# A change to a kernel

A Trainium2 kernel in raw Bass. Each change is traced through the code before it is run; then its result is given, and at the end why.

## The inputs

The reference program's inputs, by name, type and shape:

~~~text
x: float32 [3125, 64]
src: int32 [53125]
dst: int32 [53125]
edge_type_8: int32 [53125]
edge_weight: float32 [53125]
L0_gnn_weight_r: float32 [8, 64, 64]
L1_gnn_W_attn: float32 [64, 128]
L1_gnn_b_attn: float32 [64]
L1_gnn_w_out: float32 [64]
L2_gnn_Wxz: float32 [3, 64, 64]
L2_gnn_bxz: float32 [64]
L2_gnn_Whz: float32 [3, 64, 64]
L2_gnn_bhz: float32 [64]
L2_gnn_Wxr: float32 [3, 64, 64]
L2_gnn_bxr: float32 [64]
L2_gnn_Whr: float32 [3, 64, 64]
L2_gnn_bhr: float32 [64]
L2_gnn_Wxh: float32 [3, 64, 64]
L2_gnn_bxh: float32 [64]
L2_gnn_Whh: float32 [3, 64, 64]
L2_gnn_bhh: float32 [64]
L3_gnn_weight: float32 [64, 64]
L3_gnn_bias: float32 [64]
~~~

## The kernel

This version passes the check below. Parts that the changes do not touch are left out, as marked.

~~~python
from contextlib import ExitStack
import concourse.bass as bass
from concourse import mybir
from concourse.alu_op_type import AluOpType as ALU
F32, I32, BF16, I16 = mybir.dt.float32, mybir.dt.int32, mybir.dt.bfloat16, mybir.dt.int16
ACT = mybir.ActivationFunctionType
AX = mybir.AxisListType
PE_ENGINE = mybir.EngineType.PE
def gnn_kernel(nc, ins, out):
    P = 128
    N, D = ins["x"].shape
    E = ins["src"].shape[0]
    R = ins["L0_gnn_weight_r"].shape[0]
    NB = -(-N // P)
    NFULL = N // P
    NREST = N - NFULL * P
    T = -(-E // P)
    H = 8
    IT = T // (2 * H)
    assert IT * 2 * H == T and N < NB * P
    TC = -(-T // P)
    TL = T - (TC - 1) * P
# ... lines 23 to 31 stand in the diff
    CELLS = NODES * EXT
    DUMP = CELLS + (1 << 14)
    PAIRS = DUMP + T * P
    ZERO_STEPS = NB
    VB = N // P
# ... lines 37 to 42 left out
    MAIN = VB * P // BANK
# ... lines 44 to 46 left out
    GT = 4
    NG = -(-NB // GT)
# ... lines 49 to 57 left out
    with ctx:
        def sb(name, shape, dt=F32):
            return ctx.enter_context(nc.sbuf_tensor(name, shape, dt))
        def ps(name, shape, dt=F32):
            return ctx.enter_context(nc.psum_tensor(name, shape, dt))
        def sem(name):
            return ctx.enter_context(nc.semaphore(name))
        relation_rows = nc.dram_tensor("relation_rows", [NB * P, R * D], F32).ap()
        attention_rows = nc.dram_tensor("attention_rows", [NB * P, 2 * D], F32).ap()
# ... lines 67 to 70 left out
        def carve(mem, at, shape, dt=F32):
            n = 1
            for x in shape:
                n *= x
            words = n // 2 if dt in (BF16, I16) else n
            view = mem[:, at:at + words]
            view = view if dt == F32 else view.bitcast(dt)
# ... lines 78 to 84 stand in the diff
        tile_block, at = carve(big, at, [T])
        tile_ends, at = carve(big, at, [2, T])
        raw_dst, at = carve(big, at, [TC, P], I32)
        raw_src, at = carve(big, at, [TC, P], I32)
        raw_type, at = carve(big, at, [TC, P], I32)
        raw_weight, at = carve(big, at, [TC, P])
        src_hi_i, at = carve(big, at, [TC, P], I32)
        src_lo_i, at = carve(big, at, [TC, P], I32)
# ... lines 93 to 95 left out
        for _ in range(6):
# ... lines 97 to 99 left out
        local_bf, at = carve(big, at, [TC, P], BF16)
        idx_rel, at = carve(big, at, [T], I32)
        col_hi, at = carve(big, at, [T])
        col_lo, at = carve(big, at, [T])
        col_key, at = carve(big, at, [T])
        dump_at, at = carve(big, at, [T])
        dup_right, at = carve(big, at, [T, 7], BF16)
        degree_parts = dup_right[:, :, 0:3]
        w_rel, at = carve(big, at, [R, D])
        assert at <= T * D
        key_ring, eq = [], []
        at = 0
        for h in range(2):
            view, at = carve(big, at, [H * P])
            key_ring.append(view)
            view, at = carve(big, at, [H, P], BF16)
            eq.append(view)
        dup_seen, at = carve(big, at, [T + 2 * H, 4])
# ... lines 118 to 126 stand in the diff
        carried, at = carve(big, at, [EB - VB, NODES], BF16)
        Tx1, at = carve(big, at, [NB, D])
        assert at <= end
        support, at = carve(big, end, [EB, D])
        assert at <= T * D
        idx_src = sb("idx_src", [P, T], I32)
        col_local = sb("col_local", [P, T])
# ... lines 134 to 139 left out
        weight_e = score
# ... lines 141 to 160 left out
        dup_mask = sb("dup_mask", [P, 4])
# ... lines 162 to 165 left out
        ident = sb("ident", [P, P])
# ... lines 167 to 173 stand in the diff
        w_attn = sb("w_attn", [D, 2 * D])
        w_attn_t = sb("w_attn_t", [D, 2, D])
        b_attn = sb("b_attn", [P, D])
# ... lines 177 to 183 left out
        X = sb("X", [P, NB, D])
        Hn = sb("Hn", [P, NB, D])
        stat = [sb(f"stat{i}", [P, NB, 1]) for i in range(6)]
# ... lines 187 to 190 left out
        stage_mem = sb("stage_mem", [P, NB * 2 * D])
        stage = stage_mem[:, :].rearrange("p (b c) -> p b c", b=NB)
        xc, at = carve(stage_mem, 0, [NB, D])
        sq, _ = carve(stage_mem, at, [NB, D])
        shifted, at = carve(stage_mem, 0, [T])
        shift, at = carve(stage_mem, at, [T])
# ... lines 197 to 236 stand in the diff
        h_stack, at = carve(rings, at, [NODES])
        ext_t, _ = carve(rings, at, [BANK])
        ext_rest, at = carve(rings, at + BANK, [EB - VB, D])
# ... lines 240 to 254 stand in the diff
        raw_loaded = sem("raw_loaded")
# ... lines 256 to 274 left out
        mm_taken = [sem(f"mm_taken{k}") for k in range(4)]
        table_staged = sem("table_staged")
        passes = ["rel", "att"]
        table_stored = {k: sem(f"table_stored_{k}") for k in [*passes, "gcn"]}
        idx_copied = {k: sem(f"idx_copied_{k}") for k in passes}
        gathered = {k: [sem(f"gathered_{k}{h}") for h in range(2)] for k in passes}
        FREED = 2 * IT + 2
# ... lines 282 to 299 stand in the diff
        cells_turned = sem("cells_turned")
# ... lines 301 to 315 left out
        Tx1_ready = sem("Tx1_ready")
# ... lines 317 to 328 stand in the diff
        edge_vals_ready = sem("edge_vals_ready")
# ... lines 330 to 337 left out
        gates_done = sem("gates_done")
# ... lines 339 to 345 stand in the diff
        def nodes_of(i):
            if i == MAIN:
# ... lines 348 to 502 left out
        def _(pool):
# ... lines 504 to 516 left out
            pool.memset(zeros[:, :], 0.0).then_inc(consts_ready, 1)
            pool.iota(ext_col[:, :, 0], [[P, TC]], base=N - 1, channel_multiplier=1,
                      allow_small_or_imprecise_dtypes=True).then_inc(consts_ready, 1)
            pool.iota(lane_i[:, :], [[0, 4]], base=0, channel_multiplier=1).then_inc(consts_ready, 1)
            pool.iota(group_at[:, :], [[1, 4]], base=0, channel_multiplier=0).then_inc(consts_ready, 1)
            pool.iota(dump_at, [[P, T]], base=DUMP, channel_multiplier=1,
                      allow_small_or_imprecise_dtypes=True).then_inc(consts_ready, 1)
# ... lines 524 to 542 stand in the diff
                            ).then_inc(gathered[key][h], 16)
            def scatter(first, end):
                for t in range(first, end):
                    done = scattered[t // H % 2]
                    if t % H == 0 and t >= 2 * H:
                        pool.wait_ge(done, 16 * H * (t // (2 * H)))
# ... lines 549 to 561 stand in the diff
            pool.iota(node_at[:, VB * P:NODES], [[1, NODES - VB * P]], base=VB * P, channel_multiplier=0
                      ).then_inc(node_at_ready, 1)
            pool.wait_ge(table_stored["gcn"], 16)
# ... lines 565 to 569 left out
        def _(act):
            def std(k):
                act.wait_ge(var_ready, k + 1)
                act.activation(stat[3][:, :, :], stat[2][:, :, :], ACT.Sqrt).then_inc(std_ready, 1)
            def take_turned(s, to):
                for g in range(NG):
# ... lines 576 to 578 left out
                    act.activation(to[:, g * GT * P:g * GT * P + w], work[n % 2][0:D, 0:w], ACT.Copy
# ... lines 580 to 607 stand in the diff
                               banks[MAIN].rearrange("p (q b c) -> p q b c", q=QUADS, c=32), ACT.Copy).then_inc(ext_t_ready, 1)
            def take_extra(n, half):
                for g in range(NG):
                    w = min(GT, NB - g * GT) * P
                    act.wait_ge(extra_done, n + g + 1)
                    act.activation(h_stack[half * D:(half + 1) * D, g * GT * P:g * GT * P + w],
                                   work[3][half * D:(half + 1) * D, 0:w], ACT.Copy).then_inc(extra_taken, 1)
            def take_banks(k):
                for i in range(0, MAIN + 1, 2):
                    act.wait_ge(sums_done, k * (MAIN - 1) + (i + 1 if i < MAIN else 1))
                    act.activation(nodes_of(i), bank_cells(i), ACT.Copy).then_inc(bank_by_act, 1)
            std(0)
            for g in range(-(-PAIRED // GT)):
                w = min(GT, PAIRED - g * GT) * P
                act.wait_ge(pair_turned, g + 1)
                act.activation(hT_pair[:, g * GT * P:g * GT * P + w], work[g % 2][:, 0:w], ACT.Copy).then_inc(pair_taken, 1)
            for b in range(NB):
# ... lines 625 to 636 stand in the diff
            def attention_step(it, last):
                for h in range(2):
                    act.wait_ge(gathered["att"][h], (it + 1) * (16 * H))
                    if not last:
                        copy_indices(idx_src, it + 1, h, idx_copied["att"])
                    act.activation(edge_rows[:, bass.ds(it * (2 * H) + h * H, H), 0:D], rows2[h][:, :, D:2 * D],
                                   ACT.Copy).then_inc(rows_kept, 1)
                    act.wait_ge(bank_read, it * 2 + h + 3)
                    act.activation(msg[h][:, :, :], msg[h][:, :, :], ACT.Tanh).then_inc(tanh_ready, 1)
            with act.Fori(0, IT - 1) as it:
                attention_step(it, False)
# ... lines 648 to 654 stand in the diff
            take_banks(0)
# ... lines 656 to 668 left out
        def _(pe):
# ... lines 670 to 679 left out
            def clear(bank):
# ... lines 681 to 717 stand in the diff
                              ).then_inc(slot_free[key], 1)
                with pe.Fori(0, IT) as it:
                    for h in range(2):
                        _, at = nc.values_load_multi_w_load_instructions(
                            block_at[0:1, bass.ds(it * (2 * H) + h * H, H)], engines=[PE_ENGINE],
                            min_val=0, max_val=NB - 1,
                            skip_runtime_bounds_check_because="a node's block, below NB")
# ... lines 725 to 738 stand in the diff
                return pe.matmul(bank[half * D:(half + 1) * D, 0:w], rows_, cells, start=False, stop=False,
                                 skip_group_check=True)
# ... lines 741 to 846 left out
            for i in range(2):
                t = pe.transpose(work[3][0:D, i * D:(i + 1) * D], w_attn[:, i * D:(i + 1) * D], ident[0:D, 0:D])
# ... lines 849 to 859 stand in the diff
                    pe.wait_ge(mm_taken[1], g - 1)
                for b in range(g * GT, min((g + 1) * GT, NB)):
                    c = (b - g * GT) * P
# ... lines 863 to 869 stand in the diff
            for c in range(TC):
# ... lines 871 to 881 left out
            for i in range(2):
                for c in range(TC):
                    k = P if c < TC - 1 else TL
                    t = pe.matmul(work[1][0:k, i * TC + c:i * TC + c + 1], carries[0:1, i, c * P:c * P + k],
                                  ident[0:1, 0:1], start=True, stop=True)
            t.then_inc(carries_turned, 1)
            pe.wait_ge(max_ready, 1)
            for c in range(TC):
                k = P if c < TC - 1 else TL
# ... lines 891 to 899 stand in the diff
                turn_extra(6, Tx1, 1, 1 + NG + 1, b)
                g = b - 6 - NG
                if 0 <= g < NG:
                    pe.wait_ge(extra_taken, 1 + NG + 1 + NG + g)
                    for x in range(g * GT, min((g + 1) * GT, NB)):
                        c = (x - g * GT) * P
                        m = pe.matmul(work[3][:, c:c + 2 * D], h_stack[:, x * P:(x + 1) * P],
                                      w_stack[:, :, :].rearrange("d g f -> d (g f)"), start=True, stop=True,
                                      skip_group_check=True)
# ... lines 909 to 959 left out
        def _(dve):
            steps = [0]
            def then(ins):
                steps[0] += 1
                ins.then_inc(vec, 1)
                dve.wait_ge(vec, steps[0])
            def per_node(a):
                return a[:, :, :].to_broadcast([P, NB, D])
            def layernorm(k, sqrt_no):
# ... lines 969 to 973 left out
                dve.tensor_scalar(stat[2][:, :, :], stat[0][:, :, :], 1.0 / D, EPS, ALU.mult, ALU.add).then_inc(var_ready, 1)
                dve.wait_ge(std_ready, sqrt_no)
# ... lines 976 to 987 stand in the diff
                for w in range(2):
                    o = dve.tensor_scalar(onehot_t[h][:, w, :], local_ring[h][:, :], iota_part[:, w:w + 1], None,
# ... lines 990 to 1062 stand in the diff
                then(dve.tensor_tensor(rest, v, three[:, :, 0:1], ALU.subtract))
                then(dve.tensor_copy(three[:, :, 1:2], rest))
                then(dve.tensor_tensor(three[:, :, 2:3], rest, three[:, :, 1:2], ALU.subtract))
            def indices(key, out):
                then(dve.tensor_tensor(key_off, key, dump_at, ALU.subtract))
                then(dve.scalar_tensor_tensor(key_off, seen, 2.0, key_off, ALU.is_lt, ALU.mult))
                dve.tensor_tensor(out[:, :], key_off, dump_at, ALU.add).then_inc(idx_ready, 1)
# ... lines 1070 to 1152 left out
            dve.wait_ge(attn_w_turned, 1)
# ... lines 1154 to 1179 stand in the diff
            dve.tensor_tensor(stat[2][:, :, :], stat[0][:, :, :], stat[4][:, :, :], ALU.add).then_inc(var_ready, 1)
# ... lines 1181 to 1187 left out
            for g in range(NG):
                bs = slice(g * GT, min((g + 1) * GT, NB))
                n = bs.stop - bs.start
# ... lines 1191 to 1202 stand in the diff
            dve.sem_inc(rows_free["att"], 2)
            dve.sem_inc(bank_read, 2)
# ... lines 1205 to 1217 left out
                    dve.sem_inc(rows_free["att"], 1)
# ... lines 1219 to 1257 left out
                    then(dve.tensor_tensor(V[0:rows_, cs, e], V[0:rows_, cs, e], carry_cols[0:rows_, i, cs], ALU.max))
            then(scans())
            dve.tensor_tensor(flat(prefix), flat(prefix), flat(suffix), ALU.max).then_inc(max_ready, 1)
            dve.wait_ge(max_turned, 1)
# ... lines 1262 to 1276 stand in the diff
            dve.tensor_tensor(T_rows, Hn[:, :, :], per_node(dis), ALU.mult).then_inc(rows_scaled, 1)
            then(dve.tensor_tensor(bias_cheb[:, :, :], b_cheb[:, 0, :, :], b_cheb[:, 1, :, :], ALU.add))
# ... lines 1279 to 1286 left out
            for g in range(NG):
                bs = slice(g * GT, min((g + 1) * GT, NB))
# ... lines 1289 to 1349 left out
    shape = inputs["x"].shape
# ... lines 1351 to 1354 left out
~~~

## The check

Each version is built for the chip and then run in the instruction-level simulator with its race detector on. The run must end, and the outputs must be finite and agree with the reference within bounds. A version can fail by a data race, a semaphore race, a deadlock, NaN or inf, wrong values, a read of memory that it has not written, or a refusal by the build. The simulator fills memory that was never written with NaN and refuses most reads of bytes that still belong to an earlier tile.

## Change 1, to the kernel above

~~~diff
--- before.py
+++ after.py
@@ -23,9 +23,8 @@
     EFULL = E // P
     EREST = E - EFULL * P
     BANK = 512
-    ACC_BANKS = -(-(NB + 1) * D // BANK)
-    COUNTS = ACC_BANKS * BANK - 4 * (NB + 1)
-    assert COUNTS >= (NB + 1) * D
+    D1 = D + 1
+    PER_BANK = BANK // D1
     EB = -(-(N + T - 1) // P)
     EXT = EB * P
     NODES = NB * P
@@ -78,7 +77,7 @@
             if len(shape) == 2:
                 view = view.rearrange("p (a b) -> p a b", a=shape[0])
             return view, at + words
-        big = sb("big", [P, T * D])
+        big = sb("big", [P, T * D1])
         edge_rows = big[:, :].rearrange("p (t c) -> p t c", t=T)
         relation_stage, at = carve(big, 0, [NB, R * D])
         hT_pair, at = carve(big, at, [PAIRED * P])
@@ -118,9 +117,7 @@
         seen, at = carve(big, at, [T])
         key_off, at = carve(big, at, [T])
         assert at <= NB * R * D
-        pd, _ = carve(big, NB * R * D, [NB, D])
-        pd_rest, _ = carve(big, NB * R * D + NB * D, [NB, D])
-        hT_att, _ = carve(big, NB * R * D + 2 * NB * D, [NODES])
+        hT_att, _ = carve(big, NB * R * D, [NODES])
         hT_att = hT_att[0:D]
         slot_mem, at = carve(big, 0, [SLOTS, SLOT])
         turned_cells, end = carve(big, at, [TURNS, SLOT])
@@ -167,7 +164,6 @@
         iota_wide, _ = carve(big, 0, [2 * P])
         iota_row = sb("iota_row", [P, NB + 1])
         iota_bf = sb("iota_bf", [P, 2 * P], BF16)
-        ones_bf = sb("ones_bf", [P, 1], BF16)
         iota_part = sb("iota_part", [P, NB])
         zeros = sb("zeros", [P, BANK], BF16)
         fold_ident = sb("fold_ident", [P, D])
@@ -197,40 +193,39 @@
         expo, at = carve(stage_mem, at, [T])
         carry_f, at = carve(stage_mem, at, [2, T])
         carry_b, at = carve(stage_mem, at, [2, T])
-        count_parts, _ = carve(stage_mem, 3 * T, [T, 3], BF16)
-        weight_rest, _ = carve(stage_mem, 5 * T, [T, 1])
         degree_rest, _ = carve(stage_mem, 0, [T, 1])
         assert at <= NB * 2 * D
         carries = sb("carries", [1, 2, T])
         carry_cols = sb("carry_cols", [P, 2, TC])
         idx_ring = [sb(f"idx_ring{h}", [P, H], I32) for h in range(2)]
-        HOT, ROW, PART = H * (P + P // 2 + 2 * NB), H * 2 * D, H * 3 * D // 2
-        RINGS = 2 * (HOT + ROW + PART + 2 * H * D)
+        HOT, ROW = H * (2 * P + P // 2 + 2 * NB), H * 2 * D
+        RINGS = 2 * (HOT + ROW + 2 * H * D)
         rings = sb("rings", [P, RINGS])
         hot_ring = [rings[:, h * HOT:(h + 1) * HOT] for h in range(2)]
         row_ring = [rings[:, 2 * HOT + h * ROW:2 * HOT + (h + 1) * ROW] for h in range(2)]
-        part_ring = [rings[:, 2 * (HOT + ROW) + h * PART:2 * (HOT + ROW) + (h + 1) * PART] for h in range(2)]
         rows2 = [carve(row_ring[h], 0, [H, 2 * D])[0] for h in range(2)]
-        rows = [carve(row_ring[h], 0, [H, D])[0] for h in range(2)]
+        rows = [rows2[h][:, :, 0:D1] for h in range(2)]
         msg = [carve(rings, RINGS - (h + 1) * H * D, [H, D])[0] for h in range(2)]
         rest = [carve(rings, RINGS - (h + 3) * H * D, [H, D])[0] for h in range(2)]
-        parts = [carve(part_ring[h], 0, [H, 3 * D], BF16)[0] for h in range(2)]
         onehot, onehot_lo, onehot_hi, hi_parts = [], [], [], []
         onehot_t, local_ring = [], []
         for h in range(2):
             at = 0
-            for kept, shape in ((onehot, [H, 2 * P]), (onehot_lo, [H, P]), (onehot_hi, [H, NB]), (hi_parts, [H, 3 * NB])):
+            view, at = carve(hot_ring[h], at, [H, 2 * P])
+            onehot.append(view)
+            for kept, shape in ((onehot_lo, [H, P]), (onehot_hi, [H, NB]), (hi_parts, [H, 3 * NB])):
                 view, at = carve(hot_ring[h], at, shape, BF16)
                 kept.append(view)
             view, at = carve(hot_ring[h], 0, [H * P], BF16)
             local_ring.append(view)
-            view, at = carve(hot_ring[h], at, [2, H * P], BF16)
+            view, at = carve(hot_ring[h], at, [2, H * P])
             onehot_t.append(view)
+            assert at <= HOT
         V, at = carve(hot_ring[0], 0, [TC, P])
         prefix, at = carve(hot_ring[0], at, [TC, P])
         suffix, at = carve(hot_ring[1], 0, [TC, P])
-        attend_mem = sb("attend_mem", [P, (NB + 1) * 3 * D // 2])
-        attend_dst, _ = carve(attend_mem, 0, [NB + 1, 3 * D], BF16)
+        attend_mem = sb("attend_mem", [P, (NB + 1) * D])
+        attend_dst, _ = carve(attend_mem, 0, [NB + 1, D])
         T_rows, _ = carve(attend_mem, 0, [NB, D])
         sums_t, at = carve(rings, 0, [NODES])
         node_at, _ = carve(rings, 0, [NODES], I16)
@@ -240,15 +235,14 @@
         ext_parts, at = carve(rings, at, [EB - VB, 3 * D], BF16)
         assert at <= RINGS
         above = sb("above", [P, 1])
-        acc = ps("acc", [P, ACC_BANKS * BANK])
-        work = [ps(f"work{i}", [P, BANK]) for i in range(4)]
-        banks = [acc[:, i * BANK:(i + 1) * BANK] for i in range(ACC_BANKS)] + [w[:, :] for w in work]
-        assert ACC_BANKS == 4 and MAIN == 6
-        def rows_in(bank):
-            return bank[:, :].rearrange("p (t d) -> p t d", t=H)
-        msg_agg = [rows_in(work[h]) for h in range(2)]
-        rest_in = {"rel": [rows_in(work[1])] * 2, "agg": [rows_in(work[2 + h]) for h in range(2)]}
-        table_banks = [*banks[0:ACC_BANKS], *banks[ACC_BANKS + 2:]]
+        acc = ps("acc", [P, 8 * BANK])
+        banks = [acc[:, i * BANK:(i + 1) * BANK] for i in range(8)]
+        work = banks[4:8]
+        assert MAIN == 6 and (NB + 1) * P <= (MAIN + 1) * BANK and (NB + 1) % GT * P + 3 * NB <= BANK
+        node_sums = acc[0:D1]
+        degree_bank, dup_bank = work[2], work[3]
+        degree_at = (NB + 1) * P - MAIN * BANK
+        table_banks = [*banks[0:4], *banks[6:8]]
         raw_cleared = sem("raw_cleared")
         x_cleared = sem("x_cleared")
         consts_ready = sem("consts_ready")
@@ -282,18 +276,17 @@
         sum_passes = ["rel", "agg"]
         slot_free = {k: sem(f"slot_free_{k}") for k in [*sum_passes, "att"]}
         onehot_ready = {k: sem(f"onehot_ready_{k}") for k in [*sum_passes, "att"]}
-        msg_ready = {k: sem(f"msg_ready_{k}") for k in sum_passes}
-        part1_ready = {k: sem(f"part1_ready_{k}") for k in sum_passes}
-        rest_ready = {k: sem(f"rest_ready_{k}") for k in sum_passes}
-        part2_ready = {k: sem(f"part2_ready_{k}") for k in sum_passes}
         rows_free = {k: sem(f"rows_free_{k}") for k in passes}
         sums_taken = {k: sem(f"sums_taken_{k}") for k in sum_passes}
+        dups_read = sem("dups_read")
+        sums_by_act = sem("sums_by_act")
+        sums_by_dve = sem("sums_by_dve")
+        nodes_turned = sem("nodes_turned")
         keys_stored = sem("keys_stored")
         keys_here = [sem(f"keys_here{h}") for h in range(2)]
         keys_read = sem("keys_read")
         ext_loaded = sem("ext_loaded")
         ext_cleared = sem("ext_cleared")
-        dups_taken = sem("dups_taken")
         idx_ready = sem("idx_ready")
         zeroed = sem("zeroed")
         scattered = [sem(f"scattered{h}") for h in range(2)]
@@ -317,12 +310,12 @@
         last_done = sem("last_done")
         support_here = sem("support_here")
         local_here = [sem(f"local_here{h}") for h in range(2)]
-        pd_ready = sem("pd_ready")
         bank_read = sem("bank_read")
         tanh_ready = sem("tanh_ready")
         rows_kept = sem("rows_kept")
         prod_ready = sem("prod_ready")
         hi_ready = sem("hi_ready")
+        ones_ready = sem("ones_ready")
         scores_ready = sem("scores_ready")
         shifted_ready = sem("shifted_ready")
         scores_turned = sem("scores_turned")
@@ -339,7 +332,7 @@
         vec = sem("vec")
         out_stored = sem("out_stored")
         RAW_LOADS = 4 * 3 + 5
-        CONSTS = 14
+        CONSTS = 13
         PASS_SLOTS = VSLOTS + NB
         EXT_LOADS = EB - VB + 1
         block = ctx.enter_context(nc.Block())
@@ -524,19 +517,19 @@
             pool.wait_ge(consts_ready, 8)
             pool.affine_select(out=ident[:, :], in_=ident[:, :], compare_op=ALU.not_equal, fill=1.0,
                                base=0, pattern=[[-1, P]], channel_multiplier=1).then_inc(consts_ready, 1)
-            pool.memset(ones_bf[:, :], 1.0).then_inc(consts_ready, 1)
             pool.tensor_copy(iota_row[:, :], iota_wide[:, 0:NB + 1]).then_inc(consts_ready, 1)
             pool.tensor_copy(iota_bf[:, :], iota_wide).then_inc(consts_ready, 1)
             pool.memset(attend_dst[:, NB, :], 0.0).then_inc(consts_ready, 1)
             pool.memset(same_flags[:, TC * P:TC * P + 1], 0.0).then_inc(consts_ready, 1)
-            def gather(key, table, ring, width, stores):
+            def gather(key, table, ring, width, stores, shares):
                 pool.wait_ge(table_stored[key], 16 * stores)
                 with pool.Fori(0, IT) as it:
                     for h in range(2):
-                        pool.wait_ge(rows_free[key], it * 2 + h + 1)
                         pool.wait_ge(idx_copied[key], it * 2 + h + 1)
-                        pool.nop(nofuse=True)
                         for u in range(H):
+                            if u % (H // shares) == 0:
+                                pool.wait_ge(rows_free[key], it * (2 * shares) + (h * shares + u * shares // H + 1))
+                                pool.nop(nofuse=True)
                             pool.indirect_dma_start(
                                 ring[h][:, u, 0:width], None, table,
                                 bass.IndirectOffsetOnAxis(ap=idx_ring[h][:, u:u + 1], axis=0),
@@ -549,13 +542,14 @@
                     pool.indirect_dma_start(pairs_by_src, bass.IndirectOffsetOnAxis(ap=idx_by_src[:, t:t + 1], axis=0),
                                             pair_val[:, t:t + 1], None).then_inc(done, 16)
             pair_val = dup_val[:, 2 * H:]
-            gather("rel", relation_rows.rearrange("n (r f) -> (n r) f", r=R), rows, D, 5)
+            pool.wait_ge(ones_ready, 2)
+            gather("rel", relation_rows.rearrange("n (r f) -> (n r) f", r=R), rows, D, 5, 2)
             pool.wait_ge(zeroed, 16 * ZERO_STEPS)
             pool.wait_ge(idx_ready, 1)
             scatter(0, EARLY)
-            gather("att", attention_rows, rows2, 2 * D, 1)
+            gather("att", attention_rows, rows2, 2 * D, 1, 1)
             scatter(EARLY, T)
-            pool.wait_ge(slot_free["agg"], FREED)
+            pool.wait_ge(nodes_turned, 2)
             for k in range(SPANS - 1):
                 pool.iota(node_at[:, k * SPAN_CELLS:(k + 1) * SPAN_CELLS], [[32, QUADS], [P, SPAN], [1, 32]],
                           base=k * SPAN_CELLS, channel_multiplier=0).then_inc(node_at_ready, 1)
@@ -580,28 +574,18 @@
                                    ).then_inc(turn_taken, 1)
             def copy_indices(index, it, h, sem):
                 act.activation(idx_ring[h][:, :], index[:, bass.ds(it * (2 * H) + h * H, H)], ACT.Copy).then_inc(sem, 1)
-            def split_messages(key, index=None):
-                if index is not None:
+            def feed_relations():
+                for h in range(2):
+                    copy_indices(idx_rel, 0, h, idx_copied["rel"])
+                with act.Fori(0, IT - 1) as it:
                     for h in range(2):
-                        copy_indices(index, 0, h, idx_copied[key])
-                def step(it, last):
-                    for h in range(2):
-                        if key == "rel":
-                            act.wait_ge(slot_free[key], it * 2 + h + 1)
-                            source = rows[h]
-                        else:
-                            act.wait_ge(msg_ready[key], it * 2 + h + 1)
-                            source = msg_agg[h]
-                        if index is not None:
-                            act.wait_ge(gathered[key][h], (it + 1) * (16 * H))
-                            if not last:
-                                copy_indices(index, it + 1, h, idx_copied[key])
-                        act.activation(parts[h][:, :, 0:D], source[:, :, :], ACT.Copy).then_inc(part1_ready[key], 1)
-                        act.wait_ge(rest_ready[key], it * 2 + h + 1)
-                        act.activation(parts[h][:, :, D:2 * D], rest_in[key][h], ACT.Copy).then_inc(part2_ready[key], 1)
-                with act.Fori(0, IT - 1) as it:
-                    step(it, False)
-                step(IT - 1, True)
+                        act.wait_ge(gathered["rel"][h], (it + 1) * (16 * H))
+                        copy_indices(idx_rel, it + 1, h, idx_copied["rel"])
+            def take_sums(key):
+                act.wait_ge(slot_free[key], FREED)
+                for i in range(0, MAIN + 1, 2):
+                    w = min(BANK, NODES - i * BANK)
+                    act.activation(sums_t[0:D1, i * BANK:i * BANK + w], banks[i][0:D1, 0:w], ACT.Copy).then_inc(sums_by_act, 1)
             def take_ext(k):
                 act.wait_ge(slot_done, k * PASS_SLOTS + VSLOTS)
                 act.activation(ext_t.rearrange("p (b q c) -> p q b c", q=QUADS, c=32),
@@ -625,12 +609,13 @@
                 act.wait_ge(mm_done[0], b + 1)
                 act.activation(relation_stage[:, b, :], table_banks[b % len(table_banks)], ACT.Copy).then_inc(mm_taken[0], 1)
             act.wait_ge(prep_taken, 1)
-            split_messages("rel", idx_rel)
+            feed_relations()
+            take_sums("rel")
             act.wait_ge(var_ready, 2)
             act.activation(stat[3][:, :, :], stat[2][:, :, :], ACT.Sqrt).then_inc(std_ready, 1)
             std(2)
             take_turned(0, hT_att)
-            act.wait_ge(pd_ready, 1)
+            act.wait_ge(mm_taken[1], NG)
             for h in range(2):
                 copy_indices(idx_src, 0, h, idx_copied["att"])
             act.wait_ge(idx_ready, 1)
@@ -648,7 +633,7 @@
             attention_step(IT - 1, True)
             act.wait_ge(expo_ready, 1)
             act.activation(weight_e[:, :], expo[:, :], ACT.Exp).then_inc(weight_ready, 1)
-            split_messages("agg")
+            take_sums("agg")
             std(3)
             take_ext(0)
             take_extra(1, 0)
@@ -681,37 +666,50 @@
                 return pe.matmul(bank, zeros[:, 0:P], zeros[:, :], start=True, stop=False, skip_group_check=True)
             def clear_sums(key, wait=None):
                 if wait is not None:
-                    pe.wait_ge(wait, 1)
-                for i in range(ACC_BANKS):
+                    pe.wait_ge(wait, 2)
+                for i in range(MAIN + 1):
                     m = clear(banks[i])
-                    if i >= ACC_BANKS - 2:
+                    if i >= MAIN - 1:
                         m.then_inc(slot_free[key], 1)
-            def add_up(key, counted):
+            def add_up(key):
                 with pe.Fori(0, IT) as it:
                     for h in range(2):
                         _, at = nc.values_load_multi_w_load_instructions(
                             block_at[0:1, bass.ds(it * (2 * H) + h * H, H)], engines=[PE_ENGINE], min_val=0, max_val=NB - 1,
                             skip_runtime_bounds_check_because="a node's block, below NB")
-                        pe.wait_ge(onehot_ready[key], it * 2 + h + (2 if key == "rel" else 1))
+                        pe.wait_ge(onehot_ready[key], it * 2 + h + 1)
+                        if key == "rel":
+                            pe.wait_ge(gathered[key][h], (it + 1) * (16 * H))
                         for u in range(H):
-                            there = acc[:, bass.ds(at[u] * D, 2 * D)]
-                            n, what = counted(it, h * H + u)
-                            counts_there = acc[:, bass.ds(at[u] * 3 + COUNTS, 6)]
+                            if key == "rel":
+                                row = rows[h][:, u, :]
+                            else:
+                                row = (edge_rows[:, bass.ds(it * (2 * H) + (h * H + u), 1), :]
+                                       .rearrange("p a c -> p (a c)"))
                             for w in range(2):
-                                hot = onehot[h][:, u, w * P:(w + 1) * P]
-                                for k in range(3):
-                                    m = pe.matmul(there[:, w * D:(w + 1) * D], hot,
-                                                  parts[h][:, u, k * D:(k + 1) * D],
-                                                  start=False, stop=False, skip_group_check=True)
-                                m = pe.matmul(counts_there[:, 3 * w:3 * w + n], hot, what,
+                                m = pe.matmul(node_sums[:, bass.ds(at[u] * P + w * P, P)], row,
+                                              onehot[h][:, u, w * P:(w + 1) * P],
                                               start=False, stop=False, skip_group_check=True)
                             if key == "rel":
-                                m = pe.matmul(work[0][:, 0:3 * NB], onehot_lo[h][:, u, :], hi_parts[h][:, u, :],
-                                              start=False, stop=False, skip_group_check=True)
-                                m = pe.matmul(work[2 + h][:, u * 7:(u + 1) * 7], eq[h][:, u, :],
+                                if u % (H // 2) == H // 2 - 1:
+                                    m.then_inc(rows_free[key], 1)
+                                m = pe.matmul(degree_bank[:, degree_at:degree_at + 3 * NB], onehot_lo[h][:, u, :],
+                                              hi_parts[h][:, u, :], start=False, stop=False, skip_group_check=True)
+                        if key == "rel":
+                            pe.wait_ge(dups_read, it * 2 + h + 2)
+                            for u in range(H):
+                                m = pe.matmul(dup_bank[:, u * 7:(u + 1) * 7], eq[h][:, u, :],
                                               dup_right[:, bass.ds(it * (2 * H) + (h * H + u), 1), :]
                                               .rearrange("p a c -> p (a c)"), start=True, stop=True, skip_group_check=True)
                         m.then_inc(slot_free[key], 1)
+            def turn_nodes(k):
+                pe.wait_ge(sums_by_act, (k + 1) * (MAIN // 2 + 1))
+                pe.wait_ge(sums_by_dve, (k + 1) * (MAIN // 2))
+                for b in range(NB):
+                    c = b // PER_BANK * BANK + b % PER_BANK * D1
+                    t = pe.matmul(acc[:, c:c + D1], sums_t[0:D1, b * P:(b + 1) * P], ident[0:D1, 0:D1],
+                                  start=True, stop=True, skip_group_check=True)
+                t.then_inc(nodes_turned, 1)
             def look_up(key):
                 for h in range(2):
                     pe.matmul(work[2 + h][:, :], zeros[:, 0:P], zeros[:, :], start=True, stop=True
@@ -725,14 +723,10 @@
                         pe.wait_ge(onehot_ready[key], it * 2 + h + 1)
                         pe.wait_ge(bank_read, it * 2 + h + 1)
                         for u in range(H):
-                            there = (attend_dst[:, :, :].rearrange("p b c -> p (b c)")
-                                     [:, bass.ds(at[u] * (3 * D), 6 * D)])
+                            there = (attend_dst[:, :, :].rearrange("p b c -> p (b c)")[:, bass.ds(at[u] * D, 2 * D)])
                             for w in range(2):
-                                for part in range(3):
-                                    m = pe.matmul(work[2 + h][:, u * D:(u + 1) * D],
-                                                  onehot_t[h][:, w, u * P:(u + 1) * P],
-                                                  there[:, (3 * w + part) * D:(3 * w + part + 1) * D],
-                                                  start=(w == 0 and part == 0), stop=False, skip_group_check=True)
+                                m = pe.matmul(work[2 + h][:, u * D:(u + 1) * D], onehot_t[h][:, w, u * P:(u + 1) * P],
+                                              there[:, w * D:(w + 1) * D], start=(w == 0), stop=False, skip_group_check=True)
                         m.then_inc(slot_free[key], 1)
             def rows_times(bank, half, rows_, cells):
                 w = cells.shape[-1]
@@ -849,11 +843,11 @@
             t.then_inc(attn_w_turned, 1)
             pe.wait_ge(tile_info_ready, 1)
             pe.wait_ge(attn_w_taken, 1)
-            pe.matmul(work[0][:, 0:3 * NB], zeros[:, 0:P], zeros[:, 0:3 * NB], start=True, stop=False, skip_group_check=True)
             clear_sums("rel")
-            add_up("rel", counted=lambda it, u: (1, ones_bf[:, :]))
+            add_up("rel")
+            turn_nodes(0)
             turn(0, Hn, 2)
-            pe.wait_ge(dups_taken, 2)
+            pe.wait_ge(dups_read, 2 * IT + 2)
             for g in range(NG):
                 pe.wait_ge(turn_taken, g + 1)
                 if g >= 2:
@@ -863,7 +857,6 @@
                     m = pe.matmul(work[2 + g % 2][:, c:c + 2 * D], hT_att[:, b * P:(b + 1) * P],
                                   w_attn_t[:, :, :].rearrange("d a j -> d (a j)"), start=True, stop=True)
                 m.then_inc(mm_done[1], 1)
-            pe.wait_ge(pd_ready, 1)
             pe.wait_ge(mm_taken[1], NG)
             look_up("att")
             pe.wait_ge(shifted_ready, 1)
@@ -891,9 +884,9 @@
                 t = pe.transpose(work[2][:, c * P:c * P + k], prefix[0:k, c, :], ident[0:k, 0:k])
             t.then_inc(max_turned, 1)
             clear_sums("agg", sums_taken["rel"])
-            add_up("agg", counted=lambda it, u: (3, count_parts[:, bass.ds(it * (2 * H) + u, 1), :]
-                                                 .rearrange("p a c -> p (a c)")))
-            pe.wait_ge(sums_taken["agg"], 1)
+            add_up("agg")
+            turn_nodes(1)
+            pe.wait_ge(sums_taken["agg"], 2)
             propagate(0, lambda b: turn_extra(6, Hn, 0, 1, b))
             turn_sums(0)
             def second_extra(b):
@@ -976,12 +969,6 @@
                 then(dve.reciprocal(stat[4][:, :, :], stat[3][:, :, :]))
                 then(dve.tensor_tensor(sq[:, :, :], xc[:, :, :], per_node(stat[4]), ALU.mult))
                 dve.tensor_single_scalar(Hn[:, :, :], sq[:, :, :], 0.0, ALU.max).then_inc(h_ready, 1)
-            def split():
-                part = [attend_dst[:, 0:NB, k * D:(k + 1) * D] for k in range(3)]
-                then(dve.tensor_copy(part[0], pd))
-                then(dve.tensor_tensor(pd_rest, pd, part[0], ALU.subtract))
-                then(dve.tensor_copy(part[1], pd_rest))
-                dve.tensor_tensor(part[2], pd_rest, part[1], ALU.subtract).then_inc(pd_ready, 1)
             def onehot_rows(key, here, it, h):
                 dve.wait_ge(here[h], (it + 1) * 16)
                 dve.wait_ge(slot_free[key], it * 2 + h + 1)
@@ -990,73 +977,74 @@
                                           ALU.is_equal)
                 o.then_inc(onehot_ready[key], 1)
             def take_dups(it, h):
-                got = work[2 + h][:, 0:7 * H].rearrange("p (u k) -> p u k", k=7)
+                got = dup_bank[:, 0:7 * H].rearrange("p (u k) -> p u k", k=7)
                 cols = bass.ds(it * (2 * H) + h * H, H)
                 dve.tensor_reduce(dup_val[:, cols], got[:, :, 0:3], AX.X, ALU.add)
                 return dve.tensor_tensor(dup_seen[:, cols, :], got[:, :, 3:7],
-                                         dup_mask[:, :].unsqueeze(1).to_broadcast([P, H, 4]), ALU.mult)
-            def split_rest(key, it, h, source):
-                dve.wait_ge(part1_ready[key], it * 2 + h + 1)
-                if key == "rel":
-                    dve.wait_ge(onehot_ready[key], it * 2 + h + 1)
-                return dve.tensor_tensor(rest_in[key][h], source[:, :, :], parts[h][:, :, 0:D], ALU.subtract
-                                         ).then_inc(rest_ready[key], 1)
-            def split_last(key, it, h):
-                dve.wait_ge(part2_ready[key], it * 2 + h + 1)
-                return dve.tensor_tensor(parts[h][:, :, 2 * D:3 * D], rest_in[key][h], parts[h][:, :, D:2 * D],
-                                         ALU.subtract)
-            def make_messages(key, weight):
-                if key == "rel":
-                    dve.sem_inc(rows_free[key], 2)
-                    dve.sem_inc(keys_read, 2)
-                    dve.sem_inc(onehot_ready[key], 1)
+                                         dup_mask[:, :].unsqueeze(1).to_broadcast([P, H, 4]), ALU.mult
+                                         ).then_inc(dups_read, 1)
+            def relation_hots():
+                dve.sem_inc(rows_free["rel"], 4)
+                dve.sem_inc(keys_read, 2)
                 with dve.Fori(0, IT) as it:
                     for h in range(2):
                         cols = bass.ds(it * (2 * H) + h * H, H)
-                        dve.wait_ge(slot_free[key], it * 2 + h + 1)
-                        if key == "rel":
-                            dve.wait_ge(gathered[key][h], (it + 1) * (16 * H))
-                            take_dups(it, h)
-                            source = rows[h]
-                        else:
-                            source = msg_agg[h]
-                            dve.tensor_tensor(msg_agg[h], edge_rows[:, cols, :],
-                                              weight[:, cols].unsqueeze(2).to_broadcast([P, H, D]), ALU.mult
-                                              ).then_inc(msg_ready[key], 1)
-                        if key == "rel":
-                            dve.tensor_tensor(onehot_hi[h][:, :, :],
-                                              iota_row[:, 0:NB].unsqueeze(1).to_broadcast([P, H, NB]),
-                                              col_hi[:, cols].unsqueeze(2).to_broadcast([P, H, NB]),
-                                              ALU.is_equal).then_inc(hi_ready, 1)
+                        dve.wait_ge(slot_free["rel"], it * 2 + h + 1)
+                        take_dups(it, h)
+                        dve.tensor_tensor(onehot_hi[h][:, :, :],
+                                          iota_row[:, 0:NB].unsqueeze(1).to_broadcast([P, H, NB]),
+                                          col_hi[:, cols].unsqueeze(2).to_broadcast([P, H, NB]),
+                                          ALU.is_equal).then_inc(hi_ready, 1)
                         for u in range(H):
                             col = bass.ds(it * (2 * H) + (h * H + u), 1)
                             dve.tensor_scalar(onehot[h][:, u, :], iota_bf[:, :], col_local[:, col], None, ALU.is_equal)
-                            if key == "rel":
-                                dve.tensor_scalar(onehot_lo[h][:, u, :], iota_bf[:, 0:P], col_lo[:, col], None, ALU.is_equal)
-                            if key == "rel" and u == 1:
-                                dve.wait_ge(hi_ready, it * 2 + h + 1)
-                                dve.tensor_tensor(hi_parts[h].rearrange("p t (k b) -> p t k b", k=3),
-                                                  onehot_hi[h].unsqueeze(2).to_broadcast([P, H, 3, NB]),
-                                                  degree_parts[:, cols, :].unsqueeze(3).to_broadcast([P, H, 3, NB]),
-                                                  ALU.mult)
-                            if u == H // 2 - 1:
-                                split_rest(key, it, h, source)
-                                if key == "rel":
-                                    dve.wait_ge(rest_ready[key], it * 2 + h + 1)
-                                    dve.sem_inc(rows_free[key], 1)
-                        if key == "rel":
-                            dve.wait_ge(keys_here[h], (it + 1) * 16)
-                            for u in range(H):
-                                col = bass.ds(it * (2 * H) + (h * H + u), 1)
-                                o = dve.tensor_scalar(eq[h][:, u, :], key_ring[h][:, u * P:(u + 1) * P], col_key[:, col], None,
-                                                      ALU.is_equal)
-                            o.then_inc(keys_read, 1)
-                        split_last(key, it, h).then_inc(onehot_ready[key], 1)
+                            dve.tensor_scalar(onehot_lo[h][:, u, :], iota_bf[:, 0:P], col_lo[:, col], None, ALU.is_equal)
+                        dve.wait_ge(hi_ready, it * 2 + h + 1)
+                        dve.tensor_tensor(hi_parts[h].rearrange("p t (k b) -> p t k b", k=3),
+                                          onehot_hi[h].unsqueeze(2).to_broadcast([P, H, 3, NB]),
+                                          degree_parts[:, cols, :].unsqueeze(3).to_broadcast([P, H, 3, NB]), ALU.mult)
+                        dve.wait_ge(keys_here[h], (it + 1) * 16)
+                        for u in range(H):
+                            col = bass.ds(it * (2 * H) + (h * H + u), 1)
+                            o = dve.tensor_scalar(eq[h][:, u, :], key_ring[h][:, u * P:(u + 1) * P], col_key[:, col], None,
+                                                  ALU.is_equal)
+                            if u == H - 2:
+                                o.then_inc(keys_read, 1)
+                        o.then_inc(onehot_ready["rel"], 1)
+            def weighted_hots():
+                with dve.Fori(0, IT) as it:
+                    for h in range(2):
+                        dve.wait_ge(slot_free["agg"], it * 2 + h + 1)
+                        for u in range(H):
+                            col = bass.ds(it * (2 * H) + (h * H + u), 1)
+                            o = dve.tensor_scalar(onehot[h][:, u, :], iota_bf[:, :], col_local[:, col], weight_e[:, col],
+                                                  ALU.is_equal, ALU.mult)
+                        o.then_inc(onehot_ready["agg"], 1)
             S = acc[:, 0:NB * D].rearrange("p (b d) -> p b d", b=NB)
             count = stat[5]
-            def take_counts():
-                then(dve.tensor_reduce(count[:, :, :], acc[:, COUNTS:COUNTS + 3 * NB].rearrange("p (b k) -> p b k", k=3),
-                                       AX.X, ALU.add))
+            whole_banks = NB // PER_BANK * PER_BANK
+            def node_parts(to):
+                n = whole_banks // PER_BANK
+                got = acc[:, 0:n * BANK].rearrange("p (a x) -> p a x", a=n)[:, :, 0:PER_BANK * D1]
+                left = acc[:, n * BANK:n * BANK + (NB - whole_banks) * D1]
+                return ((to[:, 0:whole_banks, :].rearrange("p (a j) c -> p a j c", a=n),
+                         got.rearrange("p a (j c) -> p a j c", c=D1)),
+                        (to[:, whole_banks:NB, :], left.rearrange("p (j c) -> p j c", c=D1)))
+            def take_sums(key):
+                dve.wait_ge(slot_free[key], FREED)
+                for i in range(1, MAIN + 1, 2):
+                    dve.tensor_copy(sums_t[0:D1, i * BANK:(i + 1) * BANK], banks[i][0:D1, :]).then_inc(sums_by_dve, 1)
+            def take_counts(k):
+                dve.wait_ge(nodes_turned, k + 1)
+                for to, got in node_parts(count):
+                    o = dve.tensor_copy(to, got[..., D:D1])
+                then(o)
+            def divided_sums(key):
+                then(dve.reciprocal(stat[4][:, :, :], stat[0 if key == "rel" else 1][:, :, :]))
+                for (to, got), (by, _) in zip(node_parts(xc), node_parts(stat[4])):
+                    dve.tensor_tensor(to, got[..., 0:D], by.to_broadcast([*to.shape]), ALU.mult
+                                      ).then_inc(sums_taken[key], 1)
+                dve.wait_ge(sums_taken[key], 2)
             def split_columns(values, three, rest):
                 v = values[:, :].unsqueeze(2)
                 then(dve.tensor_copy(three[:, :, 0:1], v))
@@ -1154,26 +1142,28 @@
             dve.tensor_copy(w_attn_t[:, :, :].rearrange("d a j -> d (a j)"), work[3][0:D, 0:2 * D]).then_inc(attn_w_taken, 1)
             dve.wait_ge(ext_loaded, 16 * EXT_LOADS)
             dve.tensor_copy(ext_node_f[:, :], ext_node[:, :])
-            make_messages("rel", None)
+            for h in range(2):
+                dve.memset(rows[h][:, :, D:D1], 1.0).then_inc(ones_ready, 1)
+            relation_hots()
+            dve.wait_ge(slot_free["rel"], FREED - 1)
+            take_dups(IT, 0)
             dve.wait_ge(slot_free["rel"], FREED)
-            for h in range(2):
-                take_dups(IT, h).then_inc(dups_taken, 1)
-            dve.wait_ge(dups_taken, 2)
+            take_dups(IT, 1)
+            take_sums("rel")
+            dve.wait_ge(dups_read, 2 * IT + 2)
             then(dve.tensor_reduce(seen, dup_seen[:, 2 * H:, :], AX.X, ALU.add))
             indices(col_key, idx_by_src)
-            take_counts()
+            take_counts(0)
             then(dve.tensor_single_scalar(stat[0][:, :, :], count[:, :, :], 1.0, ALU.max))
             then(dve.tensor_single_scalar(stat[1][:, :, :], count[:, :, :], 1.0, ALU.min))
-            then(dve.reciprocal(stat[4][:, :, :], stat[0][:, :, :]))
-            dve.tensor_tensor(xc[:, :, :], S, per_node(stat[4]), ALU.mult).then_inc(sums_taken["rel"], 1)
-            dve.wait_ge(sums_taken["rel"], 1)
+            divided_sums("rel")
             then(dve.tensor_single_scalar(sq[:, :, :], xc[:, :, :], 1.0 - KEEP, ALU.mult))
             then(dve.scalar_tensor_tensor(xc[:, :, :], Hn[:, :, :], KEEP, sq[:, :, :], ALU.mult, ALU.add))
             then(dve.scalar_tensor_tensor(sq[:, :, :], xc[:, :, :], 0.0, Hn[:, :, :], ALU.max, ALU.subtract))
             then(dve.tensor_tensor(xc[:, :, :], sq[:, :, :], per_node(stat[1]), ALU.mult))
             then(dve.tensor_tensor(sq[:, :, :], xc[:, :, :], Hn[:, :, :], ALU.add))
             then(dve.tensor_tensor(X[:, :, :], X[:, :, :], sq[:, :, :], ALU.add))
-            then(dve.tensor_reduce(stat[5][:, :, :], work[0][:, 0:3 * NB].rearrange("p (k b) -> p b k", k=3), AX.X, ALU.add))
+            then(dve.tensor_reduce(stat[5][:, :, :], degree_bank[:, degree_at:degree_at + 3 * NB].rearrange("p (k b) -> p b k", k=3), AX.X, ALU.add))
             then(dve.tensor_single_scalar(stat[1][:, :, :], stat[5][:, :, :], 0.0, ALU.is_gt))
             then(dve.tensor_tensor(stat[0][:, :, :], stat[5][:, :, :], stat[1][:, :, :], ALU.mult))
             then(dve.tensor_scalar(stat[4][:, :, :], stat[1][:, :, :], -1.0, 1.0, ALU.mult, ALU.add))
@@ -1191,12 +1181,12 @@
                 dve.wait_ge(mm_done[1], g + 1)
                 got = work[2 + g % 2][:, 0:n * 2 * D].rearrange("p (b a j) -> p b a j", b=n, a=2)
                 dve.tensor_copy(stage[:, bs, 0:D], got[:, :, 0, :])
-                dve.tensor_tensor(pd[:, bs, :], got[:, :, 1, :], b_attn[:, :].unsqueeze(1).to_broadcast([P, n, D]),
+                dve.tensor_tensor(attend_dst[:, bs, :], got[:, :, 1, :], b_attn[:, :].unsqueeze(1).to_broadcast([P, n, D]),
                                   ALU.add).then_inc(mm_taken[1], 1)
             dve.wait_ge(h_ready, 2)
             dve.tensor_copy(stage[:, :, D:2 * D], Hn[:, :, :]).then_inc(table_staged, 1)
             dve.wait_ge(mm_taken[1], NG)
-            split()
+            dve.memset(edge_rows[:, :, D:D1], 1.0).then_inc(ones_ready, 1)
             then(dve.scalar_tensor_tensor(rest[0][:, 0, :], w_out[:, :], -1.0, w_out[:, :], ALU.mult, ALU.max))
             then(dve.tensor_reduce(above[:, :], rest[0][:, 0, :], AX.X, ALU.add))
             then(dve.tensor_scalar(above[:, :], above[:, :], 1.0 + 2.0 ** -10, 1.0, ALU.mult, ALU.add))
@@ -1262,15 +1252,12 @@
             then(dve.tensor_scalar(shift, work[2][:, 0:T], above[:, 0:1], None, ALU.subtract))
             dve.tensor_tensor(expo, score[:, :], shift, ALU.subtract).then_inc(expo_ready, 1)
             dve.wait_ge(weight_ready, 1)
-            split_columns(weight_e, count_parts, weight_rest)
-            make_messages("agg", weight_e)
-            dve.wait_ge(slot_free["agg"], FREED)
-            take_counts()
+            weighted_hots()
+            take_sums("agg")
+            take_counts(1)
             then(dve.tensor_single_scalar(stat[0][:, :, :], count[:, :, :], 0.0, ALU.is_equal))
             then(dve.tensor_tensor(stat[1][:, :, :], stat[0][:, :, :], count[:, :, :], ALU.add))
-            then(dve.reciprocal(stat[4][:, :, :], stat[1][:, :, :]))
-            dve.tensor_tensor(xc, S, per_node(stat[4]), ALU.mult).then_inc(sums_taken["agg"], 1)
-            dve.wait_ge(sums_taken["agg"], 1)
+            divided_sums("agg")
             then(dve.tensor_tensor(X[:, :, :], X[:, :, :], xc, ALU.add))
             layernorm(2, 4)
             dve.wait_ge(h_ready, 3)
~~~

### Trace

1. Inventory, in diff order.
 - Constants: `D1 = D + 1`, `PER_BANK = BANK // D1`; `ACC_BANKS` and `COUNTS` go.
 - `big` grows to `T * D1`; `edge_rows` has stride D1; `pd`, `pd_rest` and `ones_bf` go; `hT_att` moves to `NB * R * D`.
 - Rings: `onehot` and `onehot_t` become fp32, `parts` goes, `rows` becomes a D1-wide view of `rows2`, and `attend_dst` is fp32.
 - PSUM: one tensor of 8 banks. Sums use banks 0-6, degrees share bank 6, duplicates use bank 7.
 - Semaphores: `dups_read`, `sums_by_act`, `sums_by_dve`, `nodes_turned` and `ones_ready` are added; the split semaphores, `dups_taken` and `pd_ready` go. `CONSTS` is 13.
 - Pool: gather takes `shares`; the `node_at` wait changes.
 - ACT: `feed_relations`, `take_sums`.
 - PE: transposed sums, `turn_nodes`, single-pass lookup.
 - DVE: `relation_hots`, `weighted_hots`, new count and sum readers, a moved `keys_read` increment.

2. Shapes. `R * D` fills a 512 bank, and `h_stack` has 2*D partitions. D = 64 and R = 8 fit these, so D1 = 65 and PER_BANK = 7. MAIN = 6 and the new assert leave NB between 25 and 27; NB = 25 is used here. The last block window ends at column 26*128 = 3328, inside bank 6. `degree_at` = 3328 - 3072 = 256, and the degrees end at 331. Each 128-column output starts on a multiple of 128, so none crosses a bank. Eight banks of 512 fp32 are exactly 16 KiB.

3. Ring layout. HOT = 8*(256+64+50) = 2960 words. The carves take 2048 + 512 + 100 + 300 = 2960. `local_ring` plus `onehot_t` take 512 + 2048 = 2560. The tail `2 * H * D` per half holds `msg` and `rest` without touching `row_ring`. RINGS goes from 9504 to 10016 words, +2 KiB, while `attend_mem` loses 832 words, 3.3 KiB; `big` adds T words. The net change is small and the total cannot be formed.

4. Do the accumulating matmuls start from defined bits? `clear_sums` issues `start=True` over banks 0 to 6, all 128 partitions, before any `start=False`. By the Trainium skill's PSUM page that clears the bits of each bank and sets them again on the written columns. Sums in columns 0-255 and degrees in 256-330 of bank 6 then both accumulate, with no later `start=True` there during the pass. Bank 7 takes only `start=True` results at `u * 7`, and nothing accumulates in it.

5. Single `dup_bank`: can PE overwrite unread results? The clears give `slot_free` 2 (i = 5, 6). DVE step s waits for s+1 and reads the results of PE step s-2. PE step s waits for `dups_read` >= s+2, so `take_dups` of step s+1 is done, which read PE step s-1.
 - s = 0: needs 2, given by DVE steps 0 and 1 after the clears.
 - Middle, s = 5: needs 7, from DVE step 6, which waits for `slot_free` 7, meaning PE step 4 is complete.
 - Last, s = 2*IT-1: needs 2*IT+1, from `take_dups(IT, 0)` after `FREED - 1` = 2*IT+1, reached by PE step 2*IT-2.
 `take_dups(IT, 1)` then waits for FREED. No cycle and no overlap of bank 7. Its first read finds columns written by the table matmuls.

6. Gather shares. Waits for `rel` at it = 0 are 1, 2, 3, 4, and `dve.sem_inc(rows_free["rel"], 4)` supplies them. At it = 1 the first wait is 5, met by PE at u = 3 of step 0, after rows 0-3 have been read; u = 7 gives 6. `att` with one share keeps 2*it+h+1. The next trip's row DMAs cannot fill an earlier `gathered` count, since PE frees rows only after waiting for that count. Index copies start at 2 and the loop supplies it+1 for IT-1 trips, so the last gather is served.

7. Ones column. The two memsets of `rows[h][:, :, D:D1]` raise `ones_ready` to 2, and the pool waits for 2. The `rel` gather writes width D only. The `edge_rows` column is set after `mm_taken[1]` reaches NG, when PE has finished with `hT_att`; ACT later writes only `0:D`. PE reads it after DVE's much later `onehot_ready["agg"]`, and DVE is strict FIFO.

8. `relation_hots`, key ring. Printed lines: `dve.wait_ge(keys_here[h], (it + 1) * 16)`, then eight `tensor_scalar` instructions read `key_ring[h][:, u * P:(u + 1) * P]`. Before, the increment followed the loop: `o.then_inc(keys_read, 1)` on u = 7. Now it is `if u == H - 2: o.then_inc(keys_read, 1)`, on u = 6, and u = 7 carries only `onehot_ready`. With H = 8, columns 896 to 1023 are read after the release.

 Question: can the refill start that early? The seed is `dve.sem_inc(keys_read, 2)` for two ring halves. Steps 0 and 1 may load at counts 1 and 2; the refill of half 0 for step 2 needs 3, which is step 0's increment. That now fires at completion of u = 6. The DMA into `key_ring[0]` would then write [0, 1024) while u = 7 still has to read [896, 1024). The same holds at every middle step s with count s+3. The last two steps have no refill.

 Does another printed wait close it? `keys_here` orders load before read only. `onehot_ready` is waited on by PE. `slot_free` of step s would close it, if the loader also waited for that. The loader's lines (348 to 502) are left out and unchanged by the diff, so its exact wait is not visible. The seed of two and one increment per step describe a loader that waits for s+1 on this semaphore alone. FIFO order on DVE says that u = 6 finishes before u = 7, not that u = 7 has finished at the increment. The suspicion stays open towards a race.

9. `take_sums`. ACT copies banks 0, 2, 4, 6 (4 increments), DVE 1, 3, 5 (3); PE waits for `MAIN // 2 + 1` = 4 and `MAIN // 2` = 3. The banks are disjoint, so no collision. For i = 6 the width is 3200 - 3072 = 128. `sums_t` lies over the hot rings, whose readers ended at FREED. `turn_nodes` writes up to 7 blocks per bank in banks 0-3 after both copies. `node_parts` reads 3 banks of 7 plus 4 blocks, 25 in all. `sums_taken` gets 2 and both PE waits ask 2.

10. `sums_t` against the attention pass's load into `local_ring`: both start at rings word 0. That load is in the omitted lines too; whether it waits for PE past `turn_nodes(0)` cannot be seen. `node_at` was moved to `nodes_turned` 2, which closes that alias.

11. Bank 6 degrees: could the attention matmuls in `work[2]` overwrite them before DVE's reduce? They depend on turned `Hn` and on `turn_taken`; the `Hn` they turn comes from a layernorm that DVE issues after the degree reduce. The waits inside `turn` are left out, but its argument 2 matches `h_ready` 2.

12. Attention lookup. `attend_dst` is written up to NB-1 with `mm_taken[1]`, and block NB by the pool memset; PE waits for NG. The window `at[u] * D, 2 * D` ends with block NB. `CONSTS` 13 matches the one removed memset.

13. Weighing. Counts, banks and layout agree. The one printed line that weakens a guard is the `keys_read` increment at `u == H - 2`, released before the last read of the same ring half. It recurs on every refilled step, and a race detector needs no unlucky timing to see the missing order. The `local_ring` alias is a second possible race, met later. The forecast is a data race on `key_ring`; the reservation is the unseen loader wait.

Verdict before the run: it fails with a data race (chance of passing: 23 in 100).

### Result

The version was refused by the build.

~~~text
AssertionError: a register-held lhsT / LDWEIGHTS address is not supported with float32 operands
  line 1339, in kernel: gnn_kernel(nc, aps, out)
  line 653, in gnn_kernel: @block.tensor
  line 887, in _: add_up("agg")
  line 690, in add_up: m = pe.matmul(node_sums[:, bass.ds(at[u] * P + w * P, P)], row,
~~~

## Trying a fix

The message names `add_up("agg")`: the stationary operand `row` is a slice of `edge_rows` at `bass.ds(it * (2 * H) + (h * H + u), 1)`, so its float32 address is held in a register. The change made the rows stationary; in "rel" they sit at a fixed place, `rows[h]`. "agg" needs such a place too: after attention the row rings are idle, and `slot_free["agg"]` and `onehot_ready["agg"]` already guard a two-slot ring, so DVE can copy there. Two printed faults stand behind the refusal. Step 8's `keys_read` at `H - 2` likely lets the refill meet the last read. `clear_sums("agg")` now clears bank 6, which is `work[2]`, directly after the transposes of `prefix` into it, while DVE may not yet have read `work[2][:, 0:T]`. PE must wait for `expo_ready`.

~~~diff
--- before.py
+++ after.py
@@ -682,9 +682,5 @@
                             pe.wait_ge(gathered[key][h], (it + 1) * (16 * H))
                         for u in range(H):
-                            if key == "rel":
-                                row = rows[h][:, u, :]
-                            else:
-                                row = (edge_rows[:, bass.ds(it * (2 * H) + (h * H + u), 1), :]
-                                       .rearrange("p a c -> p (a c)"))
+                            row = rows[h][:, u, :]
                             for w in range(2):
                                 m = pe.matmul(node_sums[:, bass.ds(at[u] * P + w * P, P)], row,
@@ -884,4 +880,5 @@
                 t = pe.transpose(work[2][:, c * P:c * P + k], prefix[0:k, c, :], ident[0:k, 0:k])
             t.then_inc(max_turned, 1)
+            pe.wait_ge(expo_ready, 1)
             clear_sums("agg", sums_taken["rel"])
             add_up("agg")
@@ -1000,8 +997,4 @@
                             dve.tensor_scalar(onehot[h][:, u, :], iota_bf[:, :], col_local[:, col], None, ALU.is_equal)
                             dve.tensor_scalar(onehot_lo[h][:, u, :], iota_bf[:, 0:P], col_lo[:, col], None, ALU.is_equal)
-                        dve.wait_ge(hi_ready, it * 2 + h + 1)
-                        dve.tensor_tensor(hi_parts[h].rearrange("p t (k b) -> p t k b", k=3),
-                                          onehot_hi[h].unsqueeze(2).to_broadcast([P, H, 3, NB]),
-                                          degree_parts[:, cols, :].unsqueeze(3).to_broadcast([P, H, 3, NB]), ALU.mult)
                         dve.wait_ge(keys_here[h], (it + 1) * 16)
                         for u in range(H):
@@ -1009,11 +1002,15 @@
                             o = dve.tensor_scalar(eq[h][:, u, :], key_ring[h][:, u * P:(u + 1) * P], col_key[:, col], None,
                                                   ALU.is_equal)
-                            if u == H - 2:
-                                o.then_inc(keys_read, 1)
-                        o.then_inc(onehot_ready["rel"], 1)
+                        o.then_inc(keys_read, 1)
+                        dve.wait_ge(hi_ready, it * 2 + h + 1)
+                        dve.tensor_tensor(hi_parts[h].rearrange("p t (k b) -> p t k b", k=3),
+                                          onehot_hi[h].unsqueeze(2).to_broadcast([P, H, 3, NB]),
+                                          degree_parts[:, cols, :].unsqueeze(3).to_broadcast([P, H, 3, NB]), ALU.mult
+                                          ).then_inc(onehot_ready["rel"], 1)
             def weighted_hots():
                 with dve.Fori(0, IT) as it:
                     for h in range(2):
                         dve.wait_ge(slot_free["agg"], it * 2 + h + 1)
+                        dve.tensor_copy(rows[h], edge_rows[:, bass.ds(it * (2 * H) + h * H, H), :])
                         for u in range(H):
                             col = bass.ds(it * (2 * H) + (h * H + u), 1)
~~~

Every float32 stationary operand in `add_up` now has a fixed address. The copy takes all D1 columns, ones included, and no memory is added. `expo_ready` depends on nothing that PE does after the new wait, so no cycle arises. `keys_read` follows the eighth key read, and `hi_parts` carries `onehot_ready`, so the counts stay. Left-out loader waits for `local_ring` against `sums_t`, the SBUF total and the float32 moving operand at a register address in `look_up` remain open. Chance of passing: 57 in 100.

The patched version failed with a data race.

~~~text
RaceCondition: Single-core race (core 0)
WRITE(big) without proper synchronization with prior op READ(big) that updates table_stored_rel to 32, but this WRITE only waited on table_stored_rel >= 0. The prior op is SDMA packets on HWDGE queue of SP (qSPDynamicHW) engines 0,1,2,3,4,5,6,7,8,9,10,11,12,13,14,15 (#46 on engine 0).
Prior Instruction I-105 :  SP DMACopy wait:S[mm_taken0]>=10 out=[dt.float32@relation_rows_set+327680:[[512, 128], [65536, 5], [1, 512]]] in=[dt.float32@big_set+2560:[[27040, 128], [512, 5], [1, 512]]] queue=qSPDynamicHW mode=Copy oob_is_err=True cce_op=AluOpType.bypass single_packet=False ant_dge_precooked=True  update:S[table_stored_rel]+=16
[cut]
~~~

### A second try, on top of the first

The build refusal is gone; its cause was right, and a race that it hid now shows. The cut message gives no writing instruction. The prior instruction, I-105, is an SP store that reads `relation_stage`: `big` from word 2560, five blocks of 512, so up to 5119, and it is the store that raises `table_stored_rel` to 32. Recounted from word 0, `key_ring` and `eq` of half 0 take 1536 words, `key_ring[1]` ends at 2560, `eq[1]` at 3072, and `dup_seen` follows. The likely writer is `take_dups` or `eq[1]`. `make_messages("rel")` waited for `gathered[key][h]` before `take_dups`, and the gather waits for all five stores. `relation_hots` dropped that wait. DVE must wait for 16 * 5 on `table_stored["rel"]`; placed before both seeds, it also holds a loader released by `keys_read`.

~~~diff
--- before.py
+++ after.py
@@ -982,4 +982,5 @@
                                          ).then_inc(dups_read, 1)
             def relation_hots():
+                dve.wait_ge(table_stored["rel"], 16 * 5)
                 dve.sem_inc(rows_free["rel"], 4)
                 dve.sem_inc(keys_read, 2)
~~~

At 80 every relation store has read its part of `big`, so `take_dups`, `eq` and the key loads come after all five. The stores hang on `mm_taken[0]` from ACT, which needs nothing behind the new wait, and the gather asks for the same 80; no cycle follows and no space is added. Still open: the left-out `local_ring` load against `sums_t`, other orders that the dropped DVE wait carried, and value bounds, since the run has not reached its end. Chance of passing: 66 in 100.

The patched version passed the check.

The run confirms that the patched version builds and ends without a reported race; it was not run on a chip. The patch cures both reported faults. The `keys_read` and `expo_ready` hunks were never tested alone, and the first rests on a left-out loader wait. Given up: "agg" reads of `edge_rows` without a copy, and any overlap of DVE's relation steps with the stores and of the "agg" clears with `shift` and `expo`. Restoring DVE's `gathered` wait before `take_dups` would be another place for the second cure, with the seeds left unguarded, as they are in the kernel above, which passes.

## Why change 1 failed

The rule that decides the build comes from the message alone. The old code met neither half of it: the one-hot rows were stationary at fixed ring addresses, the message parts were the moving side, and both were bf16. `add_up("rel")` got past the check because its row is fixed as well. The register-held output and the register-held bf16 `dup_right`, a moving operand, are not that case.

The second fault is one of reuse: words that an SP store still reads may be written by a compute instruction only when the write is ordered after the store's completion, by the writer's own wait or through another engine that waited. The old DVE loop had that order at second hand, since it waited for the gathers and they start after the stores. DVE no longer reads gathered rows, so that wait looked needless, but it also guarded the reuse of `big`. The message is cut before it names the writer; the passing run shows only that the write stands behind DVE's new wait, and `take_dups` or `eq[1]` as the writer is inferred from the addresses.

On a chip. The build refuses this version, so no program exists and nothing reaches a chip.

The trace in hindsight. The `row` operand of `add_up` was visited by no step as a matmul operand. Step 7 mentions PE reading `edge_rows` only for its ones column, and step 12 checks a register-held window that is the moving operand. Legality was assumed.

No step asked what else DVE's dropped wait for `gathered["rel"]` had ordered. Step 5 followed `take_dups` on its PSUM side only, and step 8 took up the key ring only against its own refill. Neither set `dup_seen`, `eq` and `key_ring` against `relation_stage`, which starts at the same word of `big`. Step 13 was therefore wrong to call the `keys_read` increment the one printed line that weakens a guard, and its forecast of a race on `key_ring` was not the result: the build refused the version first. The passing version leaves the `local_ring` load as it was and reports no race there, so step 13's second possible race was not met.

Step 8 named `keys_read` at `u == H - 2`. The early release is printed; a race from it is likely, but no run reported it. The patched version puts the increment after the last compare, so it lacks this.

Step 9 and the agreement on banks in step 13 missed another likely race, reported by no run either: the widened "agg" clear against DVE's read of `work[2]`. Its wait on `sums_taken["rel"]` was met long before. The patched version holds that clear behind `expo_ready`.

To carry over. When a change swaps matmul operands or drops bf16 splits, list for each matmul which operand is now stationary, its dtype, and whether a loop variable sets its address; the builder here refuses a register-held float32 lhsT. When a change drops a wait because its data are no longer read, list what else it ordered, above all the reuse of memory that a DMA still reads. When a clear is widened to more PSUM banks, list every reader of the added banks and the wait that holds the clear behind it.
